# Reworking the router's top-2 selection code: one combined digit sum per expert set, double-buffered signs, and a 16-bit bit-mask decode

A Trainium2 kernel in raw Bass, reviewed for correctness before it was run.

## The reference

~~~python
import numpy as np
import jax
import jax.numpy as jnp
def _softmax(x, axis=-1):
    return jax.nn.softmax(x, axis=axis)
def _gelu(x):
    return jax.nn.gelu(x, approximate=True)
def _silu(x):
    return jax.nn.silu(x)
def _sigmoid(x):
    return jax.nn.sigmoid(x)
def _layernorm(x, axis=-1, eps=1e-05):
    m = jnp.mean(x, axis=axis, keepdims=True)
    v = jnp.var(x, axis=axis, keepdims=True)
    return (x - m) / jnp.sqrt(v + eps)
def _scatter_add(tgt, idx, src, axis=0):
    return tgt.at[idx].add(src)
def _segment_sum(src, seg, n):
    return jax.ops.segment_sum(src, seg, n)
kernel_name = 'mk_adaln_ffn_d2_seqx_r4_659ede'
def setup_inputs(seed: int=0):
    np.random.seed(seed)
    _w = jnp.asarray
    def _rec_inputs():
        import jax
        import jax.numpy as jnp
        _rk = jax.random.key(seed)
        x = -7.109e-05 + 0.9999 * jax.random.normal(jax.random.fold_in(_rk, 1), (64, 64, 512), jnp.float32)
        _lenS = 64 - jax.random.randint(jax.random.fold_in(_rk, 7), (64,), 0, max(1, 64 // 4) + 1, jnp.int32)
        _lenS2 = 64 - jax.random.randint(jax.random.fold_in(_rk, 8), (64,), 0, max(1, 64 // 4) + 1, jnp.int32)
        itok_B_0_7 = jax.random.randint(jax.random.fold_in(_rk, 11), (64,), 0, 8, jnp.int32)
        itok_B_0_6 = jax.random.randint(jax.random.fold_in(_rk, 12), (64,), 0, 7, jnp.int32)
        return (x, itok_B_0_7, itok_B_0_6)
    x, itok_B_0_7, itok_B_0_6 = _rec_inputs()
    def _L0_cond_setup():
        import jax, jax.numpy as jnp
        import numpy as np
        B, C, D, T, N_SUBJECTS = (128, 64, 64, 512, 8)
        key = jax.random.key(seed)
        kx, ks, kw = jax.random.split(key, 3)
        x = jax.random.normal(kx, (B, C, T), dtype=jnp.float32)
        subjects = jax.random.randint(ks, (B,), 0, N_SUBJECTS, dtype=jnp.int64)
        weights = jax.random.normal(kw, (N_SUBJECTS, C, D), dtype=jnp.float32) * (1.0 / C ** 0.5)
        return {'x': x, 'subjects': subjects, 'weights': weights}
    _L0_cond_all = _L0_cond_setup()
    _L0_cond_in = {k: v for k, v in _L0_cond_all.items() if k in ('weights',)}
    del _L0_cond_all
    def _L0_ffn_setup():
        import jax, jax.numpy as jnp
        import numpy as np
        GROUP_SIZE = 64
        def ternary_quant(w_fp32, g=GROUP_SIZE):
            w = w_fp32.astype(jnp.bfloat16)
            w_g = w.reshape(-1, g)
            scale = jnp.clip(jnp.mean(jnp.abs(w_g), axis=-1, keepdims=True), 1e-08, None)
            q = jnp.clip(jnp.round(w_g / scale), -1, 1)
            w_hat = (q * scale).reshape(w.shape)
            return w + jax.lax.stop_gradient(w_hat - w)
        def rms_norm(x):
            eps = jnp.finfo(x.dtype).eps.astype(jnp.float32)
            xf = x.astype(jnp.float32)
            inv = jax.lax.rsqrt(jnp.mean(xf * xf, axis=-1, keepdims=True) + eps)
            return (xf * inv).astype(x.dtype)
        key = jax.random.key(seed)
        k1, k2, k3 = jax.random.split(key, 3)
        B, S, D = (2, 512, 512)
        H = 4 * D
        x = jax.random.normal(k1, (B, S, D), dtype=jnp.float32).astype(jnp.bfloat16)
        w_gate_up = jax.random.normal(k2, (2 * H, D), dtype=jnp.float32) * 0.02
        w_proj = jax.random.normal(k3, (D, H), dtype=jnp.float32) * 0.02
        return {'x': x, 'w_gate_up': w_gate_up, 'w_proj': w_proj}
    _L0_ffn_all = _L0_ffn_setup()
    _L0_ffn_in = {k: v for k, v in _L0_ffn_all.items() if k in ('w_gate_up', 'w_proj')}
    del _L0_ffn_all
    def _L1_cond_setup():
        import jax, jax.numpy as jnp
        import numpy as np
        B, T, D_IN, D_OUT = (16, 512, 512, 512)
        N_ADAPTERS, RANK = (8, 16)
        key = jax.random.key(seed)
        k_x, k_w, k_a, k_b, k_s, k_idx = jax.random.split(key, 6)
        x = jax.random.normal(k_x, (B, T, D_IN), dtype=jnp.float32)
        W = jax.random.normal(k_w, (D_OUT, D_IN), dtype=jnp.float32) * (1.0 / np.sqrt(D_IN))
        A = jax.random.normal(k_a, (N_ADAPTERS, RANK, D_IN), dtype=jnp.float32) * 0.02
        Bm = jax.random.normal(k_b, (N_ADAPTERS, D_OUT, RANK), dtype=jnp.float32) * 0.02
        scalings = jnp.ones((N_ADAPTERS,), dtype=jnp.float32)
        adapter_idx = jax.random.randint(k_idx, (B,), 0, N_ADAPTERS, dtype=jnp.int32)
        return {'x': x, 'W': W, 'A': A, 'Bm': Bm, 'scalings': scalings, 'adapter_idx': adapter_idx}
    _L1_cond_all = _L1_cond_setup()
    _L1_cond_in = {k: v for k, v in _L1_cond_all.items() if k in ('W', 'A', 'Bm', 'scalings')}
    del _L1_cond_all
    def _L1_ffn_setup():
        import jax, jax.numpy as jnp
        import numpy as np
        TOP_K = 2
        key = jax.random.key(seed)
        k1, k2, k3, k4, k5 = jax.random.split(key, 5)
        B, S, H, O, E = (2, 256, 512, 512, 8)
        hidden_states = jax.random.normal(k1, (B, S, H), dtype=jnp.float32)
        router_w = jax.random.normal(k2, (O * E, H), dtype=jnp.float32) * 0.02
        router_b = jnp.zeros((O * E,), dtype=jnp.float32)
        expert_w = jax.random.normal(k3, (E, O, H), dtype=jnp.float32) * 0.02
        expert_b = jnp.zeros((E, O), dtype=jnp.float32)
        return {'hidden_states': hidden_states, 'router_w': router_w, 'router_b': router_b, 'expert_w': expert_w, 'expert_b': expert_b}
    _L1_ffn_all = _L1_ffn_setup()
    _L1_ffn_in = {k: v for k, v in _L1_ffn_all.items() if k in ('router_w', 'router_b', 'expert_w', 'expert_b')}
    del _L1_ffn_all
    return {'x': x, 'itok_B_0_7': itok_B_0_7, 'itok_B_0_6': itok_B_0_6, 'L0_cond_weights': _L0_cond_in['weights'], 'L0_ffn_w_gate_up': _L0_ffn_in['w_gate_up'], 'L0_ffn_w_proj': _L0_ffn_in['w_proj'], 'L1_cond_W': _L1_cond_in['W'], 'L1_cond_A': _L1_cond_in['A'], 'L1_cond_Bm': _L1_cond_in['Bm'], 'L1_cond_scalings': _L1_cond_in['scalings'], 'L1_ffn_router_w': _L1_ffn_in['router_w'], 'L1_ffn_router_b': _L1_ffn_in['router_b'], 'L1_ffn_expert_w': _L1_ffn_in['expert_w'], 'L1_ffn_expert_b': _L1_ffn_in['expert_b']}
def reference(x, itok_B_0_7, itok_B_0_6, L0_cond_weights, L0_ffn_w_gate_up, L0_ffn_w_proj, L1_cond_W, L1_cond_A, L1_cond_Bm, L1_cond_scalings, L1_ffn_router_w, L1_ffn_router_b, L1_ffn_expert_w, L1_ffn_expert_b):
    import jax
    import jax.numpy as jnp
    def _L0_cond_ref(x, subjects, weights):
        import jax, jax.numpy as jnp
        import numpy as np
        B, C, D, T, N_SUBJECTS = (128, 64, 64, 512, 8)
        w = weights[subjects]
        out = jnp.einsum('bct,bcd->bdt', x, w)
        return out
    def _L0_ffn_ref(x, w_gate_up, w_proj):
        import jax, jax.numpy as jnp
        import numpy as np
        GROUP_SIZE = 64
        def ternary_quant(w_fp32, g=GROUP_SIZE):
            w = w_fp32.astype(jnp.bfloat16)
            w_g = w.reshape(-1, g)
            scale = jnp.clip(jnp.mean(jnp.abs(w_g), axis=-1, keepdims=True), 1e-08, None)
            q = jnp.clip(jnp.round(w_g / scale), -1, 1)
            w_hat = (q * scale).reshape(w.shape)
            return w + jax.lax.stop_gradient(w_hat - w)
        def rms_norm(x):
            eps = jnp.finfo(x.dtype).eps.astype(jnp.float32)
            xf = x.astype(jnp.float32)
            inv = jax.lax.rsqrt(jnp.mean(xf * xf, axis=-1, keepdims=True) + eps)
            return (xf * inv).astype(x.dtype)
        wq_gu = ternary_quant(w_gate_up)
        gu = jnp.einsum('bsd,hd->bsh', x, wq_gu)
        gate, up = jnp.split(gu, 2, axis=-1)
        h = jax.nn.silu(gate) * up
        hn = rms_norm(h)
        wq_p = ternary_quant(w_proj)
        return jnp.einsum('bsh,dh->bsd', hn, wq_p)
    def _L1_cond_ref(x, W, A, Bm, scalings, adapter_idx):
        import jax, jax.numpy as jnp
        import numpy as np
        B, T, D_IN, D_OUT = (16, 512, 512, 512)
        N_ADAPTERS, RANK = (8, 16)
        H = jnp.einsum('btd,od->bto', x, W)
        A_b = A[adapter_idx]
        B_b = Bm[adapter_idx]
        s_b = scalings[adapter_idx]
        xa = jnp.einsum('btd,brd->btr', x, A_b)
        delta = jnp.einsum('btr,bor->bto', xa, B_b)
        delta = jax.lax.stop_gradient(delta * s_b[:, None, None])
        return H + delta
    def _L1_ffn_ref(hidden_states, router_w, router_b, expert_w, expert_b):
        import jax, jax.numpy as jnp
        import numpy as np
        TOP_K = 2
        B, S, H = hidden_states.shape
        E, O, _ = expert_w.shape
        T = B * S
        h = hidden_states.reshape(T, H)
        logits = (h @ router_w.T + router_b).reshape(T, O, E)
        probs = jax.nn.softmax(logits.astype(jnp.float32), axis=-1)
        w, sel = jax.lax.top_k(probs, TOP_K)
        w = w / jnp.sum(w, axis=-1, keepdims=True)
        w = w.astype(h.dtype)
        t_idx = jnp.arange(T)[:, None, None]
        c = jnp.zeros((T, E), dtype=h.dtype).at[t_idx, sel].add(w)
        expert_out = jnp.einsum('th,eoh->teo', h, expert_w) + expert_b[None, :, :]
        final = jnp.einsum('te,teo->to', c, expert_out)
        return final.reshape(B, S, O)
    x = x + _L0_ffn_ref(_L0_cond_ref(x, itok_B_0_7, L0_cond_weights), L0_ffn_w_gate_up, L0_ffn_w_proj)
    x = x + _L1_ffn_ref(_L1_cond_ref(x, L1_cond_W, L1_cond_A, L1_cond_Bm, L1_cond_scalings, itok_B_0_6), L1_ffn_router_w, L1_ffn_router_b, L1_ffn_expert_w, L1_ffn_expert_b)
    return x
_drawn_inputs = setup_inputs
def setup_inputs(seed=0):
    import zlib
    import numpy as np
    out = dict(_drawn_inputs(seed))
    spreads = {'L1_cond_scalings': (1.0, 0.2),
     'L1_ffn_router_b': (0.0, 0.1),
     'L1_ffn_expert_b': (0.0, 0.1)}
    factors = {}
    for name, (base, spread) in spreads.items():
        noise = np.random.default_rng([zlib.crc32(name.encode()), seed]).standard_normal(out[name].shape)
        drawn = base * np.exp(spread * noise) if base else spread * noise
        out[name] = jnp.asarray(drawn.astype(out[name].dtype))
    for name, factor in factors.items():
        out[name] = (out[name] * factor).astype(out[name].dtype)
    return out
~~~

## The kernel before

This version passed the check below.

Parts that the change does not touch are left out, as marked.

~~~python
from contextlib import ExitStack
import concourse.bass as bass
from concourse import mybir
F32 = mybir.dt.float32
F32R = mybir.dt.float32r
BF16 = mybir.dt.bfloat16
I32 = mybir.dt.int32
ALU = mybir.AluOpType
ACT = mybir.ActivationFunctionType
AX = mybir.AxisListType
P = 128
D = 512
DC = D // P
NB_SAMPLES = 64
C = 64
T = NB_SAMPLES * C
BLK = 512
SUB = BLK // P
NBLK = T // BLK
SPB = BLK // C
HID = 4 * D
HC = HID // P
GROUP = 64
E = 8
RANK = 16
NT = T // P
PT = 8
KT = 12
KD = 5
EPS = 1.1920928955078125e-07
SCALE_FLOOR = 1.0011717677116394e-08
FRONT_AT = {1: ("t0", "t1"), 3: ("xa",), 5: ("h0",), 7: ("h1",)}
def names_in_order(first):
    mix = ["mix0", "mix1"]
    if first:
        q = ["q0", "q1"]
        for j in range(HC):
            q.append(f"gu{j}")
            if j + 2 < HC:
                q.append(f"q{j + 2}")
        return mix + q
# ... lines 42 to 46 left out
FIRST = names_in_order(True)
REST = names_in_order(False)
TAIL = ["ss", "t0", "t1", "xa", "h0", "h1"]
# ... lines 50 to 61 left out
def build(nc, x, idx7, idx6, cond_w, w_gate_up, w_proj, WcT, AT, Bt, scal, rwT, rb, ewT, eb, out):
    h_dram = nc.dram_tensor("h_scratch", (NT, P, DC, 2, P), F32, kind="Internal").ap()
    lead_dram = nc.dram_tensor("lead_scratch", (NT, P, D), F32, kind="Internal").ap()
    code_dram = nc.dram_tensor("code_scratch", (NT, P, 2 * D), BF16, kind="Internal").ap()
    x1_dram = nc.dram_tensor("x1_scratch", (T, D), F32, kind="Internal").ap()
    root = ExitStack()
    with root:
        def sb(name, shape, dt, ctx=root):
            return ctx.enter_context(nc.sbuf_tensor(name, shape, dt))
        def pb(name, shape, ctx=root, dt=F32):
            return ctx.enter_context(nc.psum_tensor(name, shape, dt))
        def sem(name):
            return root.enter_context(nc.semaphore(name))
# ... lines 75 to 107 left out
        QW = 3 * D
        QG = QW // GROUP
# ... lines 110 to 131 left out
        rw_lo = sb("rw_lo", [P, DC, E, D], F32R, pbc)
        rw_hi = sb("rw_hi", [P, DC, E, D], F32R, pbc)
        hb = sb("hb", [P, 2, DC, 2, P], F32R, pbc)
        p2 = ExitStack()
        HO = D // 2
        L = sb("L", [P, 2, E, HO], F32, p2)
        top4 = sb("top4", [P, 4, HO], F32, p2)
        low4 = sb("low4", [P, 4, HO], F32, p2)
        top2 = sb("top2", [P, 2, HO], F32, p2)
        m1 = sb("m1", [P, HO], F32, p2)
        m2 = sb("m2", [P, HO], F32, p2)
        lead = sb("lead", [P, 2, D], F32, p2)
        sgn = sb("sgn", [P, E * HO], BF16, p2)
        sgn2 = sb("sgn2", [P, E * HO], BF16, p2)
        slot_code = sb("slot_code", [P, 2, 2, D], BF16, p2)
        rest = sb("rest", [P, HO], F32, p2)
        third = sb("third", [P, HO], F32, p2)
        bias_raw = sb("bias_raw", [64, D], F32, p2)
        bias_mm = sb("bias_mm", [64, D], F32R, p2)
        pick = sb("pick", [64, E, P], F32R, p2)
        pick_f = sb("pick_f", [64, E, P], F32, p2)
        pow_id = sb("pow_id", [P, E, P], BF16, p2)
        neg_id = sb("neg_id", [P, E, P], BF16, p2)
        c255 = sb("c255", [P, P], BF16, p2)
        ones_bf = sb("ones_bf", [P, HO], BF16, p2)
        plane = [pb(f"plane{s}", [P, 2, HO], p2) for s in range(4)]
        code = [pb(f"code{s}", [P, 2, HO], p2) for s in range(2)]
        p2.close()
        p3 = ExitStack()
        eb_sb = sb("eb_sb", [P, E, D], F32, p3)
        acc = sb("acc", [P, 2, D], F32, p3)
        xin = sb("xin", [P, 2, D], F32, p3)
        res = sb("res", [P, 2, D], F32, p3)
        lead_in = sb("lead_in", [P, 2, D], F32, p3)
        code_in = sb("code_in", [P, 2, 2, D], BF16, p3)
        wts = sb("wts", [P, 2, 2, D], F32, p3)
        unread = sb("unread", [P, 2, 2, D], BF16, p3)
# ... lines 169 to 244 left out
        A_USES = len(FIRST) + (NBLK - 1) * len(REST) + len(TAIL)
# ... lines 246 to 255 left out
        XB = x.rearrange("(i s p) t -> i p s t", s=SUB, p=P)
        X1B = x1_dram.rearrange("(i s p) t -> i p s t", s=SUB, p=P)
        WG = w_gate_up.rearrange("(g j p) d -> j p g d", g=2, p=P)
        WP = w_proj.rearrange("(c p) (j k) -> j p c k", p=P, k=P)
        HB = h_dram.rearrange("(i s) p c v k -> i c v p s k", s=SUB)
        HT = h_dram.rearrange("n p c v k -> n p (c v k)")
        OT = out.rearrange("(n p) d -> n p d", p=P)
        X1T = x1_dram.rearrange("(n p) d -> n p d", p=P)
        RWT = rwT.rearrange("(c p) (e o) -> e p c o", p=P, o=D)
        EWT = ewT.rearrange("(c p) (e o) -> e p c o", p=P, o=D)
        def one(ap, i):
            if isinstance(i, int):
                return ap[i]
# ... lines 269 to 272 left out
        def _(sp):
            sp.dma_start(x_mix[:, :, :], one(XB, 0)).then_inc(xmix_in, 16)
            sp.wait_ge(dconst, 1)
            def gather_mix(i):
# ... lines 277 to 281 left out
            def load_h(n, u):
                sp.dma_start(hb[:, u, :, :, :].bitcast(F32).rearrange("p c v k -> p (c v k)"), one(HT, n)).then_inc(hb_in[u], 16)
            gather_mix(0)
            for j in range(HC):
# ... lines 286 to 297 left out
            sp.wait_ge(w_lo_ready, 3)
            sp.dma_start(x_res[:, :, :], one(XB, 0)).then_inc(xres_in, 16)
            with sp.Fori(1, NBLK) as i:
                mixed = sp.snap(use(i - 1, "mix1")[0] + 1)
                sp.wait_ge(drained, mixed)
                sp.dma_start(x_mix[:, :, :], one(XB, i)).then_inc(xmix_in, 16)
                gather_mix(i)
            sp.wait_ge(drained, use(NBLK - 1, f"gu{HC - 1}")[0] + 1)
            for e in range(E):
                sp.dma_start(rraw[:, :, e, :], RWT[e]).then_inc(rraw_in[e], 16)
                if e == 3:
                    sp.wait_ge(drained, A_USES)
                    sp.wait_ge(h_stored, 16 * 4 * 2 * NBLK)
                    sp.wait_ge(x1_stored, 16 * NBLK)
                    sp.dma_start(bias_raw[0:E, :], rb).then_inc(braw_in, 16)
                    sp.dma_start(bias_raw[32:32 + E, :], rb).then_inc(braw_in, 16)
                    load_h(0, 0)
                    load_h(1, 1)
            def spill(n, u):
                sp.dma_start(one(lead_dram, n), lead[:, u, :]).then_inc(spilled, 16)
                sp.dma_start(one(code_dram, n), slot_code[:, u, :, :].rearrange("p a n -> p (a n)")).then_inc(spilled, 16)
            with sp.Fori(0, NT // 2 - 1) as m:
                left = [sp.snap(m * (2 * PT) + (u + 1) * PT) for u in range(2)]
                chosen = [sp.snap(m * 4 + (u + 1) * 2) for u in range(2)]
                for u in range(2):
                    sp.wait_ge(plane_filled, left[u])
                    load_h(m * 2 + (2 + u), u)
                    sp.wait_ge(code_read, chosen[u])
                    spill(m * 2 + u, u)
            sp.wait_ge(plane_filled, (NT - 1) * PT)
            load_h(0, 0)
            sp.wait_ge(code_read, 2 * (NT - 1))
            spill(NT - 2, 0)
            sp.wait_ge(plane_filled, NT * PT)
            for e in range(E):
                sp.dma_start(eraw[:, :, e, :], EWT[e]).then_inc(eraw_in[e], 16)
                if e == 0:
                    load_h(1, 1)
            sp.wait_ge(code_read, 2 * NT)
            spill(NT - 1, 1)
            sp.wait_ge(spilled, 32 * NT)
            def load_choices(n, u):
                sp.dma_start(lead_in[:, u, :], one(lead_dram, n)).then_inc(spill_in[u], 16)
                sp.dma_start(code_in[:, u, :, :].rearrange("p a n -> p (a n)"), one(code_dram, n)).then_inc(spill_in[u], 16)
            load_choices(0, 0)
            load_choices(1, 1)
# ... lines 344 to 348 left out
            def ahead(n, u, wait):
                sp.wait_ge(bias_step, wait)
                sp.dma_start(xin[:, u, :], one(X1T, n + 2)).then_inc(x1_in[u], 16)
            def ahead_choices(n, u, wait):
                sp.wait_ge(summed, wait)
# ... lines 354 to 366 left out
        def _(pool):
            nc.gpsimd.iota(adapter_i[:, :], pattern=[[0, 1]], base=0, channel_multiplier=1).then_inc(consts, 1)
            nc.gpsimd.memset(ident[:, :], 0.0).then_inc(ident_ready, 1)
            pool.wait_ge(ident_ready, 1)
            nc.gpsimd.affine_select(out=ident[:, :], in_=ident[:, :], compare_op=ALU.not_equal, fill=1.0,
# ... lines 372 to 394 left out
        def _(act):
# ... lines 396 to 406 left out
            def quant_in(j):
# ... lines 408 to 413 left out
                nc.scalar.activation(q_mag[:, :], q_w[:, :], ACT.Abs).then_inc(q_abs, 1)
                nc.scalar.activation(q_sign[:, :], q_w[:, :], ACT.Sign).then_inc(q_signed, 1)
            def quant_out(j):
                n, s = use(0, f"q{j}")
# ... lines 418 to 428 left out
            def hidden(i, j):
# ... lines 430 to 433 left out
                if not (isinstance(i, int) and j == 0):
                    act.wait_ge(ss_ready, i * HC + j)
                nc.scalar.activation(sq[:, :], hid[:, j % 2, :], ACT.Square).then_inc(sq_ready, 1)
            def turn(l):
                for u in range(2):
# ... lines 439 to 442 left out
                if not (isinstance(l, int) and l == NBLK - 1):
                    act.wait_ge(x1_stored, (l + 1) * 16)
                    act.dma_start(x_res[:, :, :], one(XB, l + 1)).then_inc(xres_in, 16)
            def adapt(l):
                act.wait_ge(xa_masked, l + 1)
# ... lines 448 to 461 left out
            def store_x1(i):
                act.wait_ge(x1_ready, (i + 1) * SUB)
                act.dma_start(one(X1B, i), x_res[:, :, :]).then_inc(x1_stored, 16)
            mix(0)
            quant_in(0)
# ... lines 467 to 486 left out
                    if j == 3:
                        adapt(i - 1)
                    if j == 5:
                        store_h(i - 1, 0)
                    if j == 7:
                        store_h(i - 1, 1)
                act.wait_ge(h_stored, i * 128)
            store_x1(NBLK - 1)
            turn(NBLK - 1)
            adapt(NBLK - 1)
            store_h(NBLK - 1, 0)
            store_h(NBLK - 1, 1)
            act.wait_ge(braw_in, 32)
            act.wait_ge(bzero, 1)
            nc.scalar.activation(bias_mm[0:E, :], bias_raw[0:E, :], ACT.Copy).then_inc(bhi, 1)
            nc.scalar.activation(bias_mm[32:32 + E, :], bias_raw[32:32 + E, :], ACT.Copy).then_inc(bhi, 1)
            for e in range(E):
                act.wait_ge(rraw_in[e], 16)
                nc.scalar.activation(rw_hi[:, :, e, :], rraw[:, :, e, :], ACT.Copy).then_inc(rhi, 1)
            def evacuate(n, s):
                for b in range(4):
                    act.wait_ge(plane_filled, n * PT + (4 * s + b + 1))
                    nc.scalar.activation(L[:, s, 2 * b:2 * b + 2, :], plane[b][:, :, :], ACT.Copy).then_inc(evac, 1)
            def stand(n, s):
                act.wait_ge(tour, n * (2 * KT) + (s + 1) * KT)
                if not (isinstance(n, int) and n == 0 and s == 0):
                    act.wait_ge(code_done, n * 2 + s)
                flat = L[:, s, :, :].rearrange("p e n -> p (e n)")
                nc.scalar.activation(sgn[:, :], flat, ACT.Sign).then_inc(signs, 1)
                act.wait_ge(signs, n * 6 + (3 * s + 1))
                nc.scalar.activation(sgn2[:, :], sgn[:, :], ACT.Square).then_inc(signs, 1)
                act.wait_ge(signs, n * 6 + (3 * s + 2))
                nc.scalar.activation(sgn[:, :], sgn[:, :], ACT.Relu).then_inc(signs, 1)
            def router(n, u):
                evacuate(n, 0)
                if not (isinstance(n, int) and n == 0):
                    stand(n - 1, 1)
                evacuate(n, 1)
                stand(n, 0)
            router(0, 0)
            router(1, 1)
            router(2, 0)
            with act.Fori(1, NT // 2 - 1) as m:
                router(m * 2 + 1, 1)
                router(m * 2 + 2, 0)
# ... lines 532 to 540 left out
            def weigh(n, u, trip):
                act.wait_ge(spill_in[u], trip * 32 + 32)
                if not (isinstance(n, int) and n < 2):
                    act.wait_ge(summed, n * E - E)
                nc.scalar.activation(wts[:, u, 0, :], lead_in[:, u, :], ACT.Sigmoid).then_inc(w_ready, 1)
                nc.scalar.activation(wts[:, u, 1, :], lead_in[:, u, :], ACT.Sigmoid, scale=-1.0).then_inc(w_ready, 1)
            def store(n, u):
                act.wait_ge(exp_step, n * E + E)
                act.dma_start(one(OT, n), res[:, u, :]).then_inc(out_done[u], 16)
            def load_h(n, u):
                act.dma_start(hb[:, u, :, :, :].bitcast(F32).rearrange("p c v k -> p (c v k)"), one(HT, n)).then_inc(hb_in[u], 16)
            weigh(0, 0, 0)
            weigh(1, 1, 0)
# ... lines 554 to 561 left out
        def _(dve):
            nc.vector.memset(mixw[:, :, :], 0.0).then_inc(dconst, 1)
            nc.vector.memset(ones_col[:, :], 1.0).then_inc(dconst, 1)
            dve.wait_ge(ident_ready, 2)
            nc.vector.tensor_copy(ident_bf[:, :], ident[:, :]).then_inc(dconst, 1)
            def small_weights():
                dve.wait_ge(w_hi_ready, 3)
                nc.vector.tensor_tensor(wc_lo[:, :, :], x_res[:, :, :], wc_hi[:, :, :].bitcast(F32), ALU.subtract).then_inc(w_lo_ready, 1)
                nc.vector.tensor_tensor(a_lo[:, :, :], hid[:, 0, :].rearrange("p (c n) -> p c n", c=DC),
                                        a_hi[:, :, :].bitcast(F32), ALU.subtract).then_inc(w_lo_ready, 1)
                nc.vector.tensor_tensor(b_lo[:, :], hid[:, 1, :], b_hi[:, :].bitcast(F32), ALU.subtract).then_inc(w_lo_ready, 1)
                dve.wait_ge(small_in, 32)
                dve.wait_ge(consts, 1)
                nc.vector.tensor_scalar(adapter_i[:, :], adapter_i[:, :], 4, None, ALU.logical_shift_right).then_inc(lm, 1)
                nc.vector.tensor_copy(idx_f[:, :], idx_i[:, :]).then_inc(lm, 1)
                dve.wait_ge(lm, 2)
                nc.vector.tensor_copy(adapter_f[:, :], adapter_i[:, :]).then_inc(lm, 1)
                dve.wait_ge(lm, 3)
                nc.vector.tensor_scalar(lmask[:, :], idx_f[:, :], adapter_f[:, 0:1], scal_sb[:, 0:1],
                                        ALU.is_equal, ALU.mult).then_inc(lm, 1)
            def mix(i):
                for u in range(2):
                    n, s = use(i, f"mix{u}")
                    dve.wait_ge(act_half, act_halves(i, u) + 1)
                    nc.vector.tensor_tensor(y_lo[:, 2 * u:2 * u + 2, :], slot[s % 2][:, :, :],
                                            y_hi[:, 2 * u:2 * u + 2, :].bitcast(F32), ALU.subtract).then_inc(drained, 1)
            def groups(ap):
                return ap.rearrange("p (g k) -> p g k", k=GROUP)
            def wide(ap):
                return ap.unsqueeze(2).to_broadcast([P, QG, GROUP])
            def quant(j):
                dve.wait_ge(q_abs, j + 1)
                nc.vector.tensor_reduce(q_sum[:, :], groups(q_mag[:, :]), AX.X, ALU.add).then_inc(q_step, 1)
                dve.wait_ge(q_step, 6 * j + 1)
                nc.vector.tensor_scalar(q_scale[:, :], q_sum[:, :], 1.0 / GROUP, SCALE_FLOOR, ALU.mult, ALU.max).then_inc(q_step, 1)
                dve.wait_ge(q_step, 6 * j + 2)
                nc.vector.tensor_scalar(q_thr[:, :], q_scale[:, :], 257.0 / 512.0, None, ALU.mult).then_inc(q_step, 1)
                dve.wait_ge(q_step, 6 * j + 3)
                nc.vector.tensor_tensor(groups(q_mag[:, :]), groups(q_mag[:, :]), wide(q_thr[:, :]), ALU.is_gt).then_inc(q_step, 1)
                dve.wait_ge(q_step, 6 * j + 4)
                nc.vector.tensor_tensor(groups(q_mag[:, :]), groups(q_mag[:, :]), wide(q_scale[:, :]), ALU.mult).then_inc(q_step, 1)
                dve.wait_ge(q_step, 6 * j + 5)
                dve.wait_ge(q_signed, j + 1)
# ... lines 605 to 615 left out
            def hidden(i, j):
# ... lines 617 to 627 left out
                nc.vector.tensor_tensor(hid_lo[:, j % 2, :], hid[:, j % 2, :], hid_hi[:, j % 2, :].bitcast(F32),
                                        ALU.subtract).then_inc(lo_ready, 1)
                dve.wait_ge(sq_ready, i * HC + (j + 1))
                if j == 0:
# ... lines 632 to 637 left out
            def finish(i):
# ... lines 639 to 641 left out
                if not (isinstance(i, int) and i == 0):
                    dve.wait_ge(inv_ready, i)
                nc.vector.tensor_scalar(var[:, :], slot[s % 2][:, 0, 0:SUB], 1.0 / HID, EPS, ALU.mult, ALU.add).then_inc(drained, 1)
                dve.wait_ge(inv_ready, i + 1)
                dve.wait_ge(xres_in, 16 * (i + 1))
                for k in range(SUB):
                    nc.vector.scalar_tensor_tensor(x_res[:, k, :], pj[k][:, :], inv[:, k:k + 1], x_res[:, k, :],
                                                   ALU.mult, ALU.add).then_inc(x1_ready, 1)
            def turn(l):
                for u in range(2):
                    n, s = l1_use(l, f"t{u}")
                    dve.wait_ge(act_half, l1_halves(l, u) + 1)
                    nc.vector.tensor_tensor(x1t_lo[:, 2 * u:2 * u + 2, :], slot[s % 2][:, :, :],
                                            x1t_hi[:, 2 * u:2 * u + 2, :].bitcast(F32), ALU.subtract).then_inc(drained, 1)
            def adapt(l):
                n, s = l1_use(l, "xa")
# ... lines 658 to 662 left out
                nc.vector.tensor_tensor(xa[:, :].rearrange("p (b c) -> p b c", c=C),
                                        slot[s % 2][:, 0, :].rearrange("p (b c) -> p b c", c=C),
                                        m.unsqueeze(2).to_broadcast([P, SPB, C]), ALU.mult).then_inc(xa_masked, 1)
                dve.wait_ge(xa_hi_ready, l + 1)
                nc.vector.tensor_tensor(xa_lo[:, :], xa[:, :], xa_hi[:, :].bitcast(F32), ALU.subtract).then_inc(drained, 1)
            def split_h(l, u):
                n, s = l1_use(l, f"h{u}")
                dve.wait_ge(act_half, l1_halves(l, 2 + u) + 1)
                nc.vector.tensor_tensor(ht[:, :, 1, :], slot[s % 2][:, :, :], ht[:, :, 0, :].bitcast(F32),
                                        ALU.subtract).then_inc(drained, 1)
            mix(0)
            quant(0)
# ... lines 675 to 696 left out
                    if j == 5:
                        split_h(i - 1, 0)
                    if j == 7:
                        split_h(i - 1, 1)
            finish(NBLK - 1)
            turn(NBLK - 1)
            adapt(NBLK - 1)
            split_h(NBLK - 1, 0)
            split_h(NBLK - 1, 1)
            dve.wait_ge(h_stored, 16 * 4 * 2 * NBLK)
            dve.wait_ge(x1_stored, 16 * NBLK)
            nc.vector.memset(bias_mm[:, :].bitcast(F32), 0.0).then_inc(bzero, 1)
            nc.vector.memset(c255[:, :], 255.0 / P).then_inc(b_const, 1)
            nc.vector.memset(ones_bf[:, :], 1.0).then_inc(b_const, 1)
            for e in range(E):
                nc.vector.tensor_scalar(pow_id[:, e, :], ident[:, :], float(2 ** (E - 1 - e)), None, ALU.mult).then_inc(b_const, 1)
                nc.vector.tensor_scalar(neg_id[:, e, :], ident[:, :], -float(2 ** (E - 1 - e)), None, ALU.mult).then_inc(b_const, 1)
            dve.wait_ge(bhi, 2)
            nc.vector.tensor_tensor(bias_mm[32:32 + E, :], bias_raw[32:32 + E, :], bias_mm[32:32 + E, :].bitcast(F32),
                                    ALU.subtract).then_inc(blo, 1)
            for e in range(E):
                dve.wait_ge(rhi, e + 1)
                nc.vector.tensor_tensor(rw_lo[:, :, e, :], rraw[:, :, e, :], rw_hi[:, :, e, :].bitcast(F32),
                                        ALU.subtract).then_inc(rlo, 1)
            tt = nc.vector.tensor_tensor
            FIELD = 0x7F800000
            def half(n, s, u, decode=True):
                cnt = [0]
                def step(ins):
                    ins.then_inc(tour, 1)
                    cnt[0] += 1
                def after(k):
                    dve.wait_ge(tour, n * (2 * KT) + (s * KT + k))
                ps = 1 - s
                pu = u if s == 1 else 1 - u
                do = slice(ps * HO, (ps + 1) * HO)
                eq, gt = code[ps][:, 0, :], code[ps][:, 1, :]
                def before(k):
                    return n * (2 * KD) + ((s - 1) * KD + k)
                dve.wait_ge(evac, n * PT + 4 * (s + 1))
                step(tt(top4[:, :, :], L[:, s, 0:4, :], L[:, s, 4:8, :], ALU.max))
                step(tt(low4[:, :, :], L[:, s, 0:4, :], L[:, s, 4:8, :], ALU.min))
                after(1)
                step(tt(top2[:, :, :], top4[:, 0:2, :], top4[:, 2:4, :], ALU.max))
                after(2)
                step(tt(low4[:, 0:2, :], low4[:, 0:2, :], low4[:, 2:4, :], ALU.max))
                step(tt(top4[:, 0:2, :], top4[:, 0:2, :], top4[:, 2:4, :], ALU.min))
                after(3)
                step(tt(m1[:, :], top2[:, 0, :], top2[:, 1, :], ALU.max))
                after(5)
                step(tt(low4[:, 0:2, :], low4[:, 0:2, :], top4[:, 0:2, :], ALU.max))
                step(tt(m2[:, :], top2[:, 0, :], top2[:, 1, :], ALU.min))
                after(7)
                step(tt(low4[:, 0, :], low4[:, 0, :], low4[:, 1, :], ALU.max))
                if decode:
                    dve.wait_ge(code_done, n * 2 + s)
                    nc.vector.tensor_scalar(third[:, :].bitcast(I32), eq.bitcast(I32), FIELD, None,
                                            ALU.bitwise_and).then_inc(dec, 1)
                after(9)
                step(tt(m2[:, :], m2[:, :], low4[:, 0, :], ALU.max))
                if decode:
                    dve.wait_ge(dec, before(1))
                    tt(rest[:, :], eq, third[:, :], ALU.subtract).then_inc(dec, 1)
                after(10)
                step(tt(L[:, s, 0:4, :], L[:, s, 0:4, :], m2[:, :].unsqueeze(1).to_broadcast([P, 4, HO]), ALU.subtract))
                if decode:
                    dve.wait_ge(dec, before(2))
                    nc.vector.tensor_scalar(rest[:, :].bitcast(I32), rest[:, :].bitcast(I32), FIELD, None,
                                            ALU.bitwise_and).then_inc(dec, 1)
                step(tt(L[:, s, 4:8, :], L[:, s, 4:8, :], m2[:, :].unsqueeze(1).to_broadcast([P, 4, HO]), ALU.subtract))
                assert cnt[0] == KT
                if decode:
                    dve.wait_ge(dec, before(3))
                    nc.vector.scalar_tensor_tensor(rest[:, :], gt, 0.0, rest[:, :], ALU.is_equal, ALU.mult).then_inc(dec, 1)
                if s == 0 and not (isinstance(n, int) and n < 2):
                    dve.wait_ge(spilled, n * 32 - 32)
                tt(lead[:, u, s * HO:(s + 1) * HO], m1[:, :], m2[:, :], ALU.subtract).then_inc(lead_ready, 1)
                if decode:
                    if s == 1 and not (isinstance(n, int) and n < 2):
                        dve.wait_ge(spilled, n * 32 - 32)
                    nc.vector.tensor_copy(slot_code[:, pu, 1, do], third[:, :]).then_inc(dec, 1)
                    dve.wait_ge(dec, before(KD))
                    dve.wait_ge(lead_ready, n * 2 + (s + 1))
                    tt(slot_code[:, pu, 0, do], gt, rest[:, :], ALU.max).then_inc(code_read, 1)
            def decode_last():
                k = (2 * NT - 1) * KD
                eq, gt, do = code[1][:, 0, :], code[1][:, 1, :], slice(HO, D)
                dve.wait_ge(code_done, 2 * NT)
                nc.vector.tensor_scalar(third[:, :].bitcast(I32), eq.bitcast(I32), FIELD, None, ALU.bitwise_and).then_inc(dec, 1)
                dve.wait_ge(dec, k + 1)
                tt(rest[:, :], eq, third[:, :], ALU.subtract).then_inc(dec, 1)
                nc.vector.tensor_copy(slot_code[:, 1, 1, do], third[:, :]).then_inc(dec, 1)
                dve.wait_ge(dec, k + 3)
                nc.vector.tensor_scalar(rest[:, :].bitcast(I32), rest[:, :].bitcast(I32), FIELD, None, ALU.bitwise_and).then_inc(dec, 1)
                dve.wait_ge(dec, k + 4)
                nc.vector.scalar_tensor_tensor(rest[:, :], gt, 0.0, rest[:, :], ALU.is_equal, ALU.mult).then_inc(dec, 1)
                dve.wait_ge(dec, k + 5)
                tt(slot_code[:, 1, 0, do], gt, rest[:, :], ALU.max).then_inc(code_read, 1)
            def router(n, u):
                half(n, 0, u)
                half(n, 1, u)
            half(0, 0, 0, decode=False)
            half(0, 1, 0)
            router(1, 1)
            router(2, 0)
            with dve.Fori(1, NT // 2 - 1) as m:
                router(m * 2 + 1, 1)
                router(m * 2 + 2, 0)
            router(NT - 1, 1)
            def split_expert(e):
                dve.wait_ge(ehi, e + 1)
                nc.vector.tensor_tensor(ew_lo[:, :, e, :], eraw[:, :, e, :], ew_hi[:, :, e, :].bitcast(F32),
                                        ALU.subtract).then_inc(elo, 1)
            split_expert(0)
            split_expert(1)
            decode_last()
            for e in range(2, E):
                split_expert(e)
            def total(n, e, k):
                if e == 0:
                    dve.wait_ge(w_ready, n * 2 + 2)
                if not (isinstance(n, int) and n == 0 and e < 2):
                    dve.wait_ge(summed, n * E + (e - 1))
                nc.vector.scalar_tensor_tensor(
                    unread[:, e % 2, :, :], code_in[:, k % 2, :, :], float(2 ** (E - 1 - e)), wts[:, k % 2, :, :],
                    ALU.is_equal, ALU.mult, accum_out=c_ring[:, k, e:e + 1]).then_inc(summed, 1)
            def bias(n, e, k, trip):
                u = k % 2
                if e == 0:
                    dve.wait_ge(x1_in[u], trip * 16)
                    dve.wait_ge(summed, n * E + E)
                else:
                    dve.wait_ge(bias_step, n * E + e)
                nc.vector.scalar_tensor_tensor(acc[:, u, :], eb_sb[:, e, :], c_ring[:, k, e:e + 1],
                                               (xin if e == 0 else acc)[:, u, :], ALU.mult, ALU.add).then_inc(bias_step, 1)
            def expert(n, e, k, trip):
                u = k % 2
# ... lines 834 to 840 left out
                nc.vector.scalar_tensor_tensor((res if e == E - 1 else acc)[:, u, :], ex[e][:, :], c_ring[:, k, e:e + 1],
                                               acc[:, u, :], ALU.mult, ALU.add).then_inc(exp_step, 1)
            def tile(n, k, pair):
                for e in range(E):
# ... lines 845 to 863 left out
        def _(pe):
# ... lines 865 to 868 left out
            def mix(i):
                pe.wait_ge(xmix_in, (i + 1) * 16)
                pe.wait_ge(mixw_in, (i + 1) * (16 * SPB))
                for u in range(2):
                    n, s = use(i, f"mix{u}")
                    take(n)
                    for b in range(2):
                        c = 2 * u + b
                        for k in range(SUB):
                            last = mm(slot[s % 2][:, b, k * P:(k + 1) * P], x_mix[:, k, c * P:(c + 1) * P], mixw[:, k, :],
                                      start=True, stop=True)
                    last.then_inc(filled, 1)
            def quant(j):
                n, s = use(0, f"q{j}")
# ... lines 883 to 885 left out
                for r in range(3):
                    for c in range(DC):
# ... lines 888 to 890 left out
                        last = nc.tensor.transpose(o, q_out[:, col:col + P], ident_bf[:, :])
                last.then_inc(filled, 1)
            def gu(i, j):
                n, s = use(i, f"gu{j}")
# ... lines 895 to 906 left out
            def proj(i, j):
# ... lines 908 to 910 left out
                for k in range(SUB):
                    for v, h in enumerate((hid_hi, hid_lo)):
                        last = mm(pj[k][:, :], h[:, j % 2, k * P:(k + 1) * P], wpj[:, j, :],
                                  start=(j == 0 and v == 0), stop=(j == HC - 1 and v == 1))
                last.then_inc(proj_done, 1)
            def squares(i):
                n, s = use(i + 1, "ss")
                take(n)
                pe.wait_ge(ss_ready, (i + 1) * HC)
                for k in range(SUB):
                    last = mm(slot[s % 2][:, 0, k:k + 1], sumsq[:, k * P:(k + 1) * P], ones_col[:, :], start=True, stop=True)
                last.then_inc(filled, 1)
            def turn(l):
                pe.wait_ge(x1_ready, (l + 1) * SUB)
                for u in range(2):
                    n, s = l1_use(l, f"t{u}")
                    take(n)
                    for b in range(2):
                        c = 2 * u + b
                        for k in range(SUB):
                            last = nc.tensor.transpose(slot[s % 2][:, b, k * P:(k + 1) * P],
                                                       x_res[:, k, c * P:(c + 1) * P], ident[:, :])
                    last.then_inc(filled, 1)
            def adapt(l):
                n, s = l1_use(l, "xa")
# ... lines 936 to 938 left out
                for q, (w, y, c) in enumerate(prods):
                    last = mm(slot[s % 2][:, 0, :], w[:, c, :], y[:, c, :], start=(q == 0), stop=(q == len(prods) - 1))
                last.then_inc(filled, 1)
            def linear(l, u):
                n, s = l1_use(l, f"h{u}")
                take(n)
                for b in range(2):
# ... lines 946 to 955 left out
                    last = mm(slot[s % 2][:, b, :], b_lo[:, o], xa_hi[:, :], start=False, stop=True)
                last.then_inc(filled, 1)
            pe.wait_ge(dconst, 3)
            pe.wait_ge(ident_ready, 2)
# ... lines 960 to 979 left out
                        adapt(i - 1)
                    if j == 5:
                        linear(i - 1, 0)
                    if j == 7:
                        linear(i - 1, 1)
            proj(NBLK - 1, HC - 1)
            squares(NBLK - 1)
            turn(NBLK - 1)
            adapt(NBLK - 1)
            linear(NBLK - 1, 0)
            linear(NBLK - 1, 1)
            pe.wait_ge(drained, A_USES)
            pe.wait_ge(b_const, 2 + 2 * E)
            pe.wait_ge(blo, 1)
            pe.wait_ge(pick_ready, 1)
            def codes(n, s):
                pe.wait_ge(signs, n * 6 + (3 * s + 3))
                if not (isinstance(n, int) and n == 0):
                    pe.wait_ge(code_read, n * 2 + (s - 1))
                mm(code[s][:, 0, :], c255[:, :], ones_bf[:, :], start=True, stop=False)
                for e in range(E):
                    mm(code[s][:, 0, :], neg_id[:, e, :], sgn2[:, e * HO:(e + 1) * HO], start=False, stop=(e == E - 1))
                for e in range(E):
                    last = mm(code[s][:, 1, :], pow_id[:, e, :], sgn[:, e * HO:(e + 1) * HO], start=(e == 0), stop=(e == E - 1))
                last.then_inc(code_done, 1)
            def router(n, u, trip, first=False):
                for s in range(2):
                    o = slice(s * HO, (s + 1) * HO)
                    for b in range(4):
                        if s == 0 and b == 0:
                            pe.wait_ge(hb_in[u], trip * 16 + 16)
                        if first and s == 0:
                            pe.wait_ge(rlo, 2 * b + 2)
                        else:
                            pe.wait_ge(evac, n * PT + (4 * s + b - 3))
                        for r in range(2):
                            mm(plane[b][:, r, :], pick[:, 2 * b + r, :], bias_mm[:, o], start=(r == 0), stop=False)
                        w = slice(2 * b, 2 * b + 2)
                        for c in range(DC):
                            mm(plane[b][:, :, :], hb[:, u, c, 0, :], rw_hi[:, c, w, o], start=False, stop=False)
                            mm(plane[b][:, :, :], hb[:, u, c, 1, :], rw_hi[:, c, w, o], start=False, stop=False)
                            last = mm(plane[b][:, :, :], hb[:, u, c, 0, :], rw_lo[:, c, w, o], start=False, stop=(c == DC - 1))
                        last.then_inc(plane_filled, 1)
                        if b == 1 and not first:
                            codes(n - 1, s)
# ... lines 1025 to 1031 left out
            codes(NT - 1, 0)
            def experts(m, u, first=False):
                pe.wait_ge(hb_in[u], (m + NT // 2) * 16 + 16)
                for e in range(E):
                    if first:
# ... lines 1037 to 1041 left out
                        if e == 4:
                            pe.wait_ge(code_read, 2 * NT)
                    else:
                        pe.wait_ge(exp_step, m * (2 * E) + (u * E - E + e + 1))
                    for c in range(DC):
                        mm(ex[e][:, :], hb[:, u, c, 0, :], ew_hi[:, c, e, :], start=(c == 0), stop=False)
                        mm(ex[e][:, :], hb[:, u, c, 1, :], ew_hi[:, c, e, :], start=False, stop=False)
                        last = mm(ex[e][:, :], hb[:, u, c, 0, :], ew_lo[:, c, e, :], start=False, stop=(c == DC - 1))
                    last.then_inc(ex_filled, 1)
            experts(0, 0, first=True)
            experts(0, 1)
# ... lines 1053 to 1055 left out
def kernel(**inputs):
# ... lines 1057 to 1078 left out
    for name, a in laid_out.items():
        a = np.ascontiguousarray(a)
        arrays[f"in_{name}"] = a
        args.append(nc.dram_tensor(f"in_{name}", a.shape, mybir.dt.from_np(a.dtype), kind="ExternalInput").ap())
    args.append(nc.dram_tensor("out_0", (T, D), F32, kind="ExternalOutput").ap())
# ... lines 1084 to 1087 left out
~~~

## The change

The router phase has to record, per token and output column, which expert came first and which came second. The old version built two PSUM codes, one for "equal to the second value" and one for "greater", and decoded them in five counted vector steps plus a final one. The new version maps each sign to 0, 1 or 256 with one Relu(255·sign + 1) and sums the digits with weights 2^(8-e) in 8 matmuls instead of 17. It then takes the highest power of two, subtracts it, and masks the upper 16 bits of both digits into bf16 codes in one pass. The sign buffer is doubled so that ACT's own `code_done` wait need not ask for the code matmuls of the half just before.

~~~diff
--- before.py
+++ after.py
@@ -4,8 +4,9 @@
 F32 = mybir.dt.float32
 F32R = mybir.dt.float32r
 BF16 = mybir.dt.bfloat16
 I32 = mybir.dt.int32
+U16 = mybir.dt.uint16
 ALU = mybir.AluOpType
 ACT = mybir.ActivationFunctionType
 AX = mybir.AxisListType
 P = 128
@@ -25,9 +26,9 @@
 RANK = 16
 NT = T // P
 PT = 8
 KT = 12
-KD = 5
+KD = 2
 EPS = 1.1920928955078125e-07
 SCALE_FLOOR = 1.0011717677116394e-08
 FRONT_AT = {1: ("t0", "t1"), 3: ("xa",), 5: ("h0",), 7: ("h1",)}
 def names_in_order(first):
@@ -140,21 +141,17 @@
         top2 = sb("top2", [P, 2, HO], F32, p2)
         m1 = sb("m1", [P, HO], F32, p2)
         m2 = sb("m2", [P, HO], F32, p2)
         lead = sb("lead", [P, 2, D], F32, p2)
-        sgn = sb("sgn", [P, E * HO], BF16, p2)
-        sgn2 = sb("sgn2", [P, E * HO], BF16, p2)
-        slot_code = sb("slot_code", [P, 2, 2, D], BF16, p2)
-        rest = sb("rest", [P, HO], F32, p2)
-        third = sb("third", [P, HO], F32, p2)
+        sgn = sb("sgn", [P, 2, E * HO], BF16, p2)
+        slot_code = sb("slot_code", [P, 2, 2, D], U16, p2)
+        digits = sb("digits", [P, 2, HO], F32, p2)
         bias_raw = sb("bias_raw", [64, D], F32, p2)
         bias_mm = sb("bias_mm", [64, D], F32R, p2)
         pick = sb("pick", [64, E, P], F32R, p2)
         pick_f = sb("pick_f", [64, E, P], F32, p2)
         pow_id = sb("pow_id", [P, E, P], BF16, p2)
-        neg_id = sb("neg_id", [P, E, P], BF16, p2)
-        c255 = sb("c255", [P, P], BF16, p2)
-        ones_bf = sb("ones_bf", [P, HO], BF16, p2)
+        one_col = sb("one_col", [P, 1], F32, p2)
         plane = [pb(f"plane{s}", [P, 2, HO], p2) for s in range(4)]
         code = [pb(f"code{s}", [P, 2, HO], p2) for s in range(2)]
         p2.close()
         p3 = ExitStack()
@@ -314,9 +311,9 @@
                     load_h(0, 0)
                     load_h(1, 1)
             def spill(n, u):
                 sp.dma_start(one(lead_dram, n), lead[:, u, :]).then_inc(spilled, 16)
-                sp.dma_start(one(code_dram, n), slot_code[:, u, :, :].rearrange("p a n -> p (a n)")).then_inc(spilled, 16)
+                sp.dma_start(one(code_dram, n), slot_code[:, u, :, :].bitcast(BF16).rearrange("p a n -> p (a n)")).then_inc(spilled, 16)
             with sp.Fori(0, NT // 2 - 1) as m:
                 left = [sp.snap(m * (2 * PT) + (u + 1) * PT) for u in range(2)]
                 chosen = [sp.snap(m * 4 + (u + 1) * 2) for u in range(2)]
                 for u in range(2):
@@ -495,8 +492,9 @@
             turn(NBLK - 1)
             adapt(NBLK - 1)
             store_h(NBLK - 1, 0)
             store_h(NBLK - 1, 1)
+            act.wait_ge(b_const, 1)
             act.wait_ge(braw_in, 32)
             act.wait_ge(bzero, 1)
             nc.scalar.activation(bias_mm[0:E, :], bias_raw[0:E, :], ACT.Copy).then_inc(bhi, 1)
             nc.scalar.activation(bias_mm[32:32 + E, :], bias_raw[32:32 + E, :], ACT.Copy).then_inc(bhi, 1)
@@ -508,16 +506,14 @@
                     act.wait_ge(plane_filled, n * PT + (4 * s + b + 1))
                     nc.scalar.activation(L[:, s, 2 * b:2 * b + 2, :], plane[b][:, :, :], ACT.Copy).then_inc(evac, 1)
             def stand(n, s):
                 act.wait_ge(tour, n * (2 * KT) + (s + 1) * KT)
-                if not (isinstance(n, int) and n == 0 and s == 0):
-                    act.wait_ge(code_done, n * 2 + s)
+                if not isinstance(n, int) or n * 2 + s > 1:
+                    act.wait_ge(code_done, n * 2 + (s - 1))
                 flat = L[:, s, :, :].rearrange("p e n -> p (e n)")
-                nc.scalar.activation(sgn[:, :], flat, ACT.Sign).then_inc(signs, 1)
-                act.wait_ge(signs, n * 6 + (3 * s + 1))
-                nc.scalar.activation(sgn2[:, :], sgn[:, :], ACT.Square).then_inc(signs, 1)
-                act.wait_ge(signs, n * 6 + (3 * s + 2))
-                nc.scalar.activation(sgn[:, :], sgn[:, :], ACT.Relu).then_inc(signs, 1)
+                nc.scalar.activation(sgn[:, s, :], flat, ACT.Sign).then_inc(signs, 1)
+                act.wait_ge(signs, n * 4 + (2 * s + 1))
+                nc.scalar.activation(sgn[:, s, :], sgn[:, s, :], ACT.Relu, scale=255.0, bias=one_col[:, :]).then_inc(signs, 1)
             def router(n, u):
                 evacuate(n, 0)
                 if not (isinstance(n, int) and n == 0):
                     stand(n - 1, 1)
@@ -705,13 +701,11 @@
             split_h(NBLK - 1, 1)
             dve.wait_ge(h_stored, 16 * 4 * 2 * NBLK)
             dve.wait_ge(x1_stored, 16 * NBLK)
             nc.vector.memset(bias_mm[:, :].bitcast(F32), 0.0).then_inc(bzero, 1)
-            nc.vector.memset(c255[:, :], 255.0 / P).then_inc(b_const, 1)
-            nc.vector.memset(ones_bf[:, :], 1.0).then_inc(b_const, 1)
+            nc.vector.memset(one_col[:, :], 1.0).then_inc(b_const, 1)
             for e in range(E):
-                nc.vector.tensor_scalar(pow_id[:, e, :], ident[:, :], float(2 ** (E - 1 - e)), None, ALU.mult).then_inc(b_const, 1)
-                nc.vector.tensor_scalar(neg_id[:, e, :], ident[:, :], -float(2 ** (E - 1 - e)), None, ALU.mult).then_inc(b_const, 1)
+                nc.vector.tensor_scalar(pow_id[:, e, :], ident[:, :], float(2 ** (E - e)), None, ALU.mult).then_inc(b_const, 1)
             dve.wait_ge(bhi, 2)
             nc.vector.tensor_tensor(bias_mm[32:32 + E, :], bias_raw[32:32 + E, :], bias_mm[32:32 + E, :].bitcast(F32),
                                     ALU.subtract).then_inc(blo, 1)
             for e in range(E):
@@ -719,8 +713,18 @@
                 nc.vector.tensor_tensor(rw_lo[:, :, e, :], rraw[:, :, e, :], rw_hi[:, :, e, :].bitcast(F32),
                                         ALU.subtract).then_inc(rlo, 1)
             tt = nc.vector.tensor_tensor
             FIELD = 0x7F800000
+            FOLD = 0x7B80
+            def highest(chosen):
+                nc.vector.tensor_scalar(digits[:, 0, :].bitcast(I32), chosen.bitcast(I32), FIELD, None,
+                                        ALU.bitwise_and).then_inc(dec, 1)
+            def others(chosen):
+                tt(digits[:, 1, :], chosen, digits[:, 0, :], ALU.subtract).then_inc(dec, 1)
+            def keep(u, s):
+                upper = digits[:, :, :].bitcast(U16).rearrange("p a (n b) -> p a n b", b=2)[:, :, :, 1]
+                nc.vector.tensor_scalar(slot_code[:, u, :, s * HO:(s + 1) * HO], upper, FOLD, None,
+                                        ALU.bitwise_and).then_inc(code_read, 1)
             def half(n, s, u, decode=True):
                 cnt = [0]
                 def step(ins):
                     ins.then_inc(tour, 1)
@@ -729,9 +733,9 @@
                     dve.wait_ge(tour, n * (2 * KT) + (s * KT + k))
                 ps = 1 - s
                 pu = u if s == 1 else 1 - u
                 do = slice(ps * HO, (ps + 1) * HO)
-                eq, gt = code[ps][:, 0, :], code[ps][:, 1, :]
+                chosen = code[ps][:, 0, :]
                 def before(k):
                     return n * (2 * KD) + ((s - 1) * KD + k)
                 dve.wait_ge(evac, n * PT + 4 * (s + 1))
                 step(tt(top4[:, :, :], L[:, s, 0:4, :], L[:, s, 4:8, :], ALU.max))
@@ -749,50 +753,35 @@
                 after(7)
                 step(tt(low4[:, 0, :], low4[:, 0, :], low4[:, 1, :], ALU.max))
                 if decode:
                     dve.wait_ge(code_done, n * 2 + s)
-                    nc.vector.tensor_scalar(third[:, :].bitcast(I32), eq.bitcast(I32), FIELD, None,
-                                            ALU.bitwise_and).then_inc(dec, 1)
+                    highest(chosen)
                 after(9)
                 step(tt(m2[:, :], m2[:, :], low4[:, 0, :], ALU.max))
                 if decode:
                     dve.wait_ge(dec, before(1))
-                    tt(rest[:, :], eq, third[:, :], ALU.subtract).then_inc(dec, 1)
+                    others(chosen)
                 after(10)
                 step(tt(L[:, s, 0:4, :], L[:, s, 0:4, :], m2[:, :].unsqueeze(1).to_broadcast([P, 4, HO]), ALU.subtract))
-                if decode:
-                    dve.wait_ge(dec, before(2))
-                    nc.vector.tensor_scalar(rest[:, :].bitcast(I32), rest[:, :].bitcast(I32), FIELD, None,
-                                            ALU.bitwise_and).then_inc(dec, 1)
                 step(tt(L[:, s, 4:8, :], L[:, s, 4:8, :], m2[:, :].unsqueeze(1).to_broadcast([P, 4, HO]), ALU.subtract))
                 assert cnt[0] == KT
-                if decode:
-                    dve.wait_ge(dec, before(3))
-                    nc.vector.scalar_tensor_tensor(rest[:, :], gt, 0.0, rest[:, :], ALU.is_equal, ALU.mult).then_inc(dec, 1)
                 if s == 0 and not (isinstance(n, int) and n < 2):
                     dve.wait_ge(spilled, n * 32 - 32)
                 tt(lead[:, u, s * HO:(s + 1) * HO], m1[:, :], m2[:, :], ALU.subtract).then_inc(lead_ready, 1)
                 if decode:
                     if s == 1 and not (isinstance(n, int) and n < 2):
                         dve.wait_ge(spilled, n * 32 - 32)
-                    nc.vector.tensor_copy(slot_code[:, pu, 1, do], third[:, :]).then_inc(dec, 1)
                     dve.wait_ge(dec, before(KD))
                     dve.wait_ge(lead_ready, n * 2 + (s + 1))
-                    tt(slot_code[:, pu, 0, do], gt, rest[:, :], ALU.max).then_inc(code_read, 1)
+                    keep(pu, ps)
             def decode_last():
                 k = (2 * NT - 1) * KD
-                eq, gt, do = code[1][:, 0, :], code[1][:, 1, :], slice(HO, D)
                 dve.wait_ge(code_done, 2 * NT)
-                nc.vector.tensor_scalar(third[:, :].bitcast(I32), eq.bitcast(I32), FIELD, None, ALU.bitwise_and).then_inc(dec, 1)
+                highest(code[1][:, 0, :])
                 dve.wait_ge(dec, k + 1)
-                tt(rest[:, :], eq, third[:, :], ALU.subtract).then_inc(dec, 1)
-                nc.vector.tensor_copy(slot_code[:, 1, 1, do], third[:, :]).then_inc(dec, 1)
-                dve.wait_ge(dec, k + 3)
-                nc.vector.tensor_scalar(rest[:, :].bitcast(I32), rest[:, :].bitcast(I32), FIELD, None, ALU.bitwise_and).then_inc(dec, 1)
-                dve.wait_ge(dec, k + 4)
-                nc.vector.scalar_tensor_tensor(rest[:, :], gt, 0.0, rest[:, :], ALU.is_equal, ALU.mult).then_inc(dec, 1)
-                dve.wait_ge(dec, k + 5)
-                tt(slot_code[:, 1, 0, do], gt, rest[:, :], ALU.max).then_inc(code_read, 1)
+                others(code[1][:, 0, :])
+                dve.wait_ge(dec, k + 2)
+                keep(1, 1)
             def router(n, u):
                 half(n, 0, u)
                 half(n, 1, u)
             half(0, 0, 0, decode=False)
@@ -817,9 +806,9 @@
                     dve.wait_ge(w_ready, n * 2 + 2)
                 if not (isinstance(n, int) and n == 0 and e < 2):
                     dve.wait_ge(summed, n * E + (e - 1))
                 nc.vector.scalar_tensor_tensor(
-                    unread[:, e % 2, :, :], code_in[:, k % 2, :, :], float(2 ** (E - 1 - e)), wts[:, k % 2, :, :],
+                    unread[:, e % 2, :, :], code_in[:, k % 2, :, :], float(2 ** (E - e)), wts[:, k % 2, :, :],
                     ALU.is_equal, ALU.mult, accum_out=c_ring[:, k, e:e + 1]).then_inc(summed, 1)
             def bias(n, e, k, trip):
                 u = k % 2
                 if e == 0:
@@ -988,20 +977,18 @@
             adapt(NBLK - 1)
             linear(NBLK - 1, 0)
             linear(NBLK - 1, 1)
             pe.wait_ge(drained, A_USES)
-            pe.wait_ge(b_const, 2 + 2 * E)
+            pe.wait_ge(b_const, 1 + E)
             pe.wait_ge(blo, 1)
             pe.wait_ge(pick_ready, 1)
             def codes(n, s):
-                pe.wait_ge(signs, n * 6 + (3 * s + 3))
+                pe.wait_ge(signs, n * 4 + (2 * s + 2))
                 if not (isinstance(n, int) and n == 0):
                     pe.wait_ge(code_read, n * 2 + (s - 1))
-                mm(code[s][:, 0, :], c255[:, :], ones_bf[:, :], start=True, stop=False)
                 for e in range(E):
-                    mm(code[s][:, 0, :], neg_id[:, e, :], sgn2[:, e * HO:(e + 1) * HO], start=False, stop=(e == E - 1))
-                for e in range(E):
-                    last = mm(code[s][:, 1, :], pow_id[:, e, :], sgn[:, e * HO:(e + 1) * HO], start=(e == 0), stop=(e == E - 1))
+                    last = mm(code[s][:, 0, :], pow_id[:, e, :], sgn[:, s, e * HO:(e + 1) * HO],
+                              start=(e == 0), stop=(e == E - 1))
                 last.then_inc(code_done, 1)
             def router(n, u, trip, first=False):
                 for s in range(2):
                     o = slice(s * HO, (s + 1) * HO)
~~~

## The check

The check is the build for the chip, then a run in the instruction-level simulator with its race detector on. The run must end, and the outputs must be finite and agree with the reference within bounds. The ways it can end:

A. it passes
B. a data race: two accesses to the same memory (SBUF, PSUM or DRAM) that nothing orders, a PSUM bank conflict among them
C. a semaphore race: a wait that different increments can meet, or an increment or clear that is not ordered with a wait and can change what the wait sees
D. deadlock or hang: instructions wait on each other for ever, whether the build finds the cycle, the simulator stops, or the run times out
E. NaN or inf turns up in an output or on the way
F. wrong values: finite, but they differ from the reference by more than the check allows
G. a read of memory that was never written or still holds another tile's data, or an access out of bounds
H. the build refuses the kernel: no space, an operand or instruction that the hardware rules do not allow, or a check of the builder such as low-precision accumulation
I. the chip stops the program with an error

## The review, before the run

**Encoding.** `ACT.Relu, scale=255.0, bias=one_col` maps signs -1, 0, 1 to 0, 1, 256, all exact in bf16. `pow_id` holds 2^(8-e), so an equal expert adds 2^1..2^8 and a greater one adds 2^9..2^16. `m2` is the second largest value, so at most one expert is greater. All the equal digits together come to at most 510, so nothing carries into 2^9, and the fp32 sum is exact.

**Decode.** `FIELD` keeps the leading power of two, and `others` subtracts it. `FOLD` = 0x7B80 is 0x7F80 without bit 10, which is exponent bit 3.
- 2^16 is 0x4780 and becomes 0x4380 = 256. 2^9 is 0x4400 and becomes 0x4000 = 2.
- 2^1..2^8 have biased exponents 128..135, where that bit is already clear, so they stay.
- Both slots therefore hold 2^(8-e), which matches `float(2 ** (E - e))` in `total`.
- For a three-way tie the cleared mantissa leaves the lowest remaining index.
- With m1 == m2 the slots swap against the old version, but `lead` is 0 and both weights are 0.5.
- Slot 0 remains the larger expert and meets `wts[:, u, 0, :]`.

**`signs`.** There are two increments per `stand`, four per tile. The waits `n * 4 + (2 * s + 1)` and `n * 4 + (2 * s + 2)` match.

**`sgn[:, s, :]`.** ACT writes it and PE reads it. `stand(n, s)` must follow `codes(n-1, s)`, which brings `code_done` to 2(n-1)+s+1 = 2n+s-1, exactly the wait. n=0 is rightly exempt, and `stand(1, 0)` waits for 1. This is looser than before, so it adds no cycle.

**`dec`.** `highest` and `others` give KD=2. `before(k)` is (2n+s-1)·2+k. There are 2·NT-1 decodes before `decode_last`, so its k+1 and k+2 are right.

**`code[s]` in PSUM.** Each tile is one full 2 KiB bank. Only `[:, 0, :]` is written and read, and e=0 starts the group. PE rewrites it after `code_read` 2n+s-1. `keep` supplies that increment, and it waits for `others`, the last reader.

**`digits`.** The read-after-write cases have `dec` waits. `highest` overwrites a digit that the earlier `keep` read on the same engine. The nearest likeness in the passing version is that `top2` reads `top4`, which is rewritten after only `after(2)`.

**`slot_code`.** `keep` writes both slots of one half. The `spilled` wait for n≥2, the `lead_ready` wait and the `code_read` counts used by `spill` all still fit. Each tile gets two `keep`s before its spill.

**`one_col`.** Its memset is the first `b_const` increment, and ACT waits for 1. PE waits for 1+E = 9, which is one memset plus eight `pow_id` writes. ACT has issued every store that DVE waits for before that memset, so there is no cycle.

**Overlays.** `sgn` takes the bytes of the old `sgn` and `sgn2`, and `digits` those of `rest` and `third`, so offsets up to `pow_id` do not move. `code_in` and `wts` land on `sgn` and `slot_code`, but only after `spilled` 32·NT, which follows the last code and decode.

**Least trust.** The weakest place is `digits[:, :, :].bitcast(U16)` with a stride-2 pick, together with a 16-bit `bitwise_and`. This needs the builder to scale the last dimension. The shapes then agree at [P, 2, HO], and index 1 is the high half. The offset of 2 bytes is legal: the Trainium skill's SBUF page asks only for element alignment. Its DVE operand page says a uint16 stream is zero-extended in raw-bit mode and its low 16 bits written back. 0x7B80 fits either signedness. The spill bitcasts back to BF16, so the DMA does not cast.

Chances: A 83%, B 3%, C 1%, D 2%, E 1%, F 3%, G 1%, H 6%, I 0%.

Forecast: A

## The result

The version passed the check.

## Why

The version passed, so the build took the operands and the race detector was satisfied. The output agreed with the reference. What follows is why the riskiest places hold by the lines.

**The digit base and the mask fit each other.** Relu turns signs -1, 0, 1 into 0, 1, 256. `pow_id` holds `float(2 ** (E - e))`, so an equal expert adds 2^1..2^8 and a greater one adds 2^9..2^16. `FOLD = 0x7B80` keeps all exponent bits but one, the bit worth 8.
- Biased exponents 128..135 (2^1..2^8) have that bit clear and stay.
- Exponents 136..143 (2^9..2^16) have it set and drop by 8, back to 2^1..2^8.

Both slots thus hold 2^(8-e), which `total` compares against.

The old base `2 ** (E - 1 - e)` would break this. For e = 7 the equal digit would be 2^0, 0x3F80, which the mask turns into 0x3B80. The greater digit would be 2^8, which the mask leaves alone. Neither would equal 1.0.

**The sum does not carry.** `m2` is the second largest value, so at most one expert is greater. The equal digits sum to at most 510, below 2^9. The total stays far inside fp32's exact integers, and the factors are zeros and powers of two that bf16 holds exactly.

**Sign buffer.** `stand(n, s)` overwrites the half that `codes(n-1, s)` read. That call is the (2n+s-1)th, and the wait is `act.wait_ge(code_done, n * 2 + (s - 1))`. This wait alone would not cover a single `sgn`, whose last reader would be the code call just before, number 2n+s. The `tour` wait in `stand` covers even that, because the last three counted steps of `half(n, s)` are issued after `dve.wait_ge(code_done, n * 2 + s)`. So the `code_done` wait in `stand` is already implied. `signs` rises four per tile, as `n * 4 + (2 * s + 2)` expects. Leaving the old factor 6 would make PE wait for counts that never come.

**Decode counts.** Only `highest` and `others` raise `dec`, so KD = 2. Decode number 2n+s-1, counted from 0, waits for `n * (2 * KD) + ((s - 1) * KD + k)`. `others` waits for 1 and `keep` for 2, which covers both reads after writes. Leaving KD at 5 would make the first `dve.wait_ge(dec, before(KD))` ask for 5 when only 2 can arrive, and DVE would hang.

**PSUM code and spill.** `keep` raises `code_read` after `others`, the last reader of `code`. So the wait before `codes(n, s)` still guards the bank. One instruction writes both slots, so that count also means both are ready for `spill`. For tiles n ≥ 2, `dve.wait_ge(spilled, n * 32 - 32)` covers the spill of tile n-2 from the same buffer.

**Constants.** `one_col` is the first `b_const` increment, and ACT waits for 1. PE waits for `1 + E`, which is that memset and eight `pow_id` writes.

**16-bit view.** `digits` bitcast to U16 and split `b=2` has the low half at index 0 and the high half at index 1. The pass shows that the builder scaled the last dimension and that the halves came out in that order.

**Not settled.** Only the pass is shown, so the margin to the value bounds is not. Whether the inputs hold exact ties is not shown either. The tie cases rest on the arithmetic, and a dedicated test of them is not run.

## On a chip

A simulator pass leaves open whether the chip's Relu gives 1 and 256 exactly. The Trainium skill's page "ScalarE: Activation LUTs" gives relu a table-generation budget of one ulp; an fp32 error of that size is one that rounding to bf16 should remove at these values; this is reasoning and not run. A chip run of the stride-2 uint16 mask is also not shown.

## The review in hindsight

The forecast was right. The deciding step was working `FOLD` out at both ends of each digit range: "2^16 is 0x4780 and becomes 0x4380 = 256. 2^9 is 0x4400 and becomes 0x4000 = 2". The count of `code_done` as 2n+s-1 against the new wait was also right, but the review did not say that the `tour` wait in `stand` already implies it: DVE waits for `code_done` 2n+s before the last three steps that `tour` counts.

The place named least trustworthy, the U16 view of `digits`, was a fair doubt that the code alone could not close. The run closed it.

Two arguments were thinner than they could have been. The reuse of `digits` was closed by likeness to `top4`, which does not carry it: the step that rewrites `top4[:, 0:2, :]` also reads it, and `highest` does not read `digits`. Inside the loop a stronger reason was at hand: before `highest` comes `after(7)`, which counts steps issued after the previous `keep`. `decode_last` has no `after(7)`, but its wait for `code_done` `2 * NT` covers the `keep` before it: PE raises that count only after waiting for `elo` 2, which `split_expert(1)` raises after that `keep`.

The overlay paragraph also stopped early. By the declared sizes, if tiles are packed in order, `unread` covers `digits` and `bias_raw`. That is safe for `digits` because `total` writes `unread` only after `w_ready`, which follows the spills and so the last `keep`, but the review did not say it.

## What to carry to other kernels

When several flags are packed into one number and unpacked with a bit mask, write out the exponent bits at both ends of every digit range. A mask that drops one exponent bit leaves one digit range in place and folds another onto it only if that bit is clear across the first and set across the second.

When instructions are removed from a counted chain, recompute every factor that counts them, on each engine that waits. When a buffer is doubled and its wait loosened, name the exact earlier reader of the same half, check that the new count reaches it, and see whether another wait already implies it.
